# A change to a kernel

A Trainium2 kernel in raw Bass. Each change is traced through the code before it is run; then its result is given, and at the end why.

## The inputs

From the reference program:

~~~python
kernel_name = 'mk_recurrent_d2_jaxref_r8_8f3f67'
~~~

The reference program's inputs, by name, type and shape:

~~~text
L0_attn_w: float32 [4, 512, 128]
L0_attn_Wq: float32 [128, 128]
L0_attn_Wk: float32 [128, 128]
L0_attn_Wv: float32 [128, 128]
L0_attn_Wr: float32 [128, 128]
L0_attn_u_bias: float32 [16, 8]
L0_attn_v_bias: float32 [16, 8]
L0_ffn_w_gate: int32 [384, 128]
L0_ffn_w_up: int32 [384, 128]
L0_ffn_w_down: int32 [128, 384]
L1_attn_Wqkv: float32 [384, 128]
L1_attn_bqkv: float32 [384]
L1_attn_Wproj: float32 [128, 128]
L1_attn_bproj: float32 [128]
L1_ffn_Wr: float32 [128, 8]
L1_ffn_Wi: float32 [8, 128, 128]
L1_ffn_Wo: float32 [8, 128, 128]
~~~

## The kernel

This version passes the check below. Parts that the changes do not touch are left out, as marked.

~~~python
from contextlib import ExitStack
import numpy as np
import concourse.bass as bass
from concourse import mybir
from concourse.alu_op_type import AluOpType as ALU
ACT = mybir.ActivationFunctionType
AX = mybir.AxisListType
F32 = mybir.dt.float32
BF16 = mybir.dt.bfloat16
F16 = mybir.dt.float16
I32 = mybir.dt.int32
P = 128
NB, L, D = 4, 512, 128
H, DH = 16, 8
TPB = L // P
T = NB * TPB
HID = 384
E_CNT, TOPK = 8, 2
SCALE = 1.0 / float(np.sqrt(np.float32(DH)))
DEQ = 1.0 / 127.0
EPS = 1e-5
BIG = 1e30
G_TOP = 2.0 ** 14
P_TOP = 2.0 ** 12
SPLITS = 3
VW = SPLITS * (DH + 1)
ROWS = SPLITS * SPLITS * DH
T_LAG, LOW_LAG, V_LAG = 3, 4, 5
WIDE = L + P
WQ, WV, WK, WG, WU, WD, WI, WP, WQKV = 0, 1, 2, 3, 6, 9, 12, 20, 21
WBLOCKS = 24
QKVR = 3 * D + E_CNT
def tables():
    freq = (1.0 / 10000.0 ** (np.arange(0, D, 2, dtype=np.float64) / D)).astype(np.float32).astype(np.float64)
    f = np.repeat(freq, 2)[:, None]
    odd = (np.arange(D) % 2)[:, None]
    def waves(pos):
        return np.where(odd, np.cos(f * pos), np.sin(f * pos))
    key = np.arange(L, dtype=np.float64)[None, :]
    turn = f * (key - (L - 1))
    low = waves(key)
    up = waves(key - (2 * L - 1))
    cos_t = np.cos(turn)
    sin_t = np.where(odd, -np.sin(turn), np.sin(turn))
    rot = np.stack([np.concatenate([cos_t[:, c:c + L // 2], sin_t[:, c:c + L // 2]], 1) for c in (0, L // 2)], 1)
    mask = np.zeros((P, TPB, WIDE), np.float32)
    for tile in range(TPB):
        q = tile * P + np.arange(P)[:, None]
        k = np.arange(L)[None, :]
        bad = np.where(k < (tile + 1) * P, k > q, k < q + 2)
        mask[:, tile, :L][bad] = -BIG
        kd = tile * P + np.arange(P)[None, :]
        mask[:, tile, L:][kd < q + 2] = -BIG
    tri = np.tile((np.arange(E_CNT)[None, :] < np.arange(E_CNT)[:, None]).astype(np.float32).reshape(1, -1), (P, 1))
    last = np.zeros((P, T), np.float32)
    last[P - 1, TPB - 1::TPB] = BIG
    small = np.concatenate([np.eye(P, dtype=np.float32), tri, last], 1)
    def halves(a):
        hi = a.astype(np.float16)
        return np.stack([hi, (a - hi.astype(np.float64)).astype(np.float16)], 2)
    return {
# ... lines 62 to 66 left out
def build(nc, w, Wq, Wk, Wv, Wr, u_bias, v_bias, w_gate, w_up, w_down,
          Wqkv, bqkv, Wproj, bproj, Wr1, Wi, Wo, c_small, c_waves, c_rot, c_mask, out):
    ctx = ExitStack()
    with ctx:
        def sb(name, shape, dt=F32):
            return ctx.enter_context(nc.sbuf_tensor(name, shape, dt))
        def sem(name):
            return ctx.enter_context(nc.semaphore(name))
        qv_parts = nc.dram_tensor("qv_parts", (H, NB, SPLITS, DH, L), BF16, kind="Internal").ap()
        qu_parts = nc.dram_tensor("qu_parts", (H, NB, SPLITS, DH, L), BF16, kind="Internal").ap()
        k_parts = nc.dram_tensor("k_parts", (H, NB, 5, DH, L), BF16, kind="Internal").ap()
        wr_parts = nc.dram_tensor("wr_parts", (H, 5, DH, 2 * D), BF16, kind="Internal").ap()
# ... lines 79 to 91 left out
        small = sb("small", [P, P + E_CNT * E_CNT + T])
        ident = small[:, 0:P]
        tri = small[:, P:P + E_CNT * E_CNT]
        last_key = small[:, P + E_CNT * E_CNT:]
        waves = sb("waves", [P, 2, 2, L], F16)
        rot = sb("rot", [P, 2, L])
        mask = sb("mask", [P, TPB, WIDE])
        ub_col = sb("ub_col", [P, 1])
        vb_col = sb("vb_col", [P, 1])
        ub_row = sb("ub_row", [P, D])
        b_row = sb("b_row", [P, QKVR])
        bp_row = sb("bp_row", [P, D])
        arena = sb("arena", [P, 3 * NB * SPLITS * L // 2])
        parts = arena[:, :].bitcast(BF16).rearrange("p (a b s n) -> p a b s n", a=3, b=NB, s=SPLITS)
        qkv = arena[:, 0:T * QKVR].rearrange("p (t c) -> p t c", t=T)
        rest = sb("rest", [P, 2, L])
        v_parts = sb("v_parts", [P, T, H, VW], BF16)
        v_now = sb("v_now", [P, 2, D])
        norms = sb("norms", [P, 2])
        reach = sb("reach", [P, 1])
        sigma = sb("sigma", [P, 1])
        scale_in = sb("scale_in", [P, 1])
        scale_neg = sb("scale_neg", [P, 1])
        ones = sb("ones", [P, P])
        v_next = sb("v_next", [P, T, D])
        neg_s = sb("neg_s", [P, H, T])
        shift = sb("shift", [P, H, T])
        ffn = sb("ffn", [P, T, D])
        o_all = sb("o_all", [P, T, H, DH + 1])
        qu_st = sb("qu_st", [ROWS, 2, L], BF16)
        qv_st = sb("qv_st", [ROWS, 2, L], BF16)
        k_st = sb("k_st", [ROWS, 2, L], BF16)
        wr_st = sb("wr_st", [ROWS, 2 * D], BF16)
        work = sb("work", [P, 8708])
        def area(at, *shape):
            n = int(np.prod(shape))
            names = "abcd"[:len(shape)]
            return work[:, at:at + n].rearrange(f"p ({' '.join(names)}) -> p {' '.join(names)}",
                                                **dict(zip(names, shape)))
        turned_g = area(0, 2, L)
        g_sum = area(1024, 2, L // 2)
        s_sb = area(1536, 4, WIDE)
        prob = area(4096, 4, WIDE)
        probT = area(6656, 2, L).bitcast(F16).rearrange("p a (s n) -> p a s n", s=2)
        g_sb = area(7680, 2, 2 * L // 2 + 2).bitcast(F16).rearrange("p a (s n) -> p a s n", s=2)
        peak = sb("peak", [P, 2])
        pace = sb("pace", [P, 2])
        bank = [ctx.enter_context(nc.psum_tensor(f"bank{i}", [P, 2, 512], F32)) for i in range(4)]
        def B(i):
            return bank[i // 2][:, i % 2, :]
        in_x = [sem(f"in_x{i}") for i in range(2)]
        in_w0, in_wint, in_w1, in_small, in_tab, in_bias, in_b1 = (
            sem(n) for n in ("in_w0", "in_wint", "in_w1", "in_small", "in_tab", "in_bias", "in_b1"))
        block = ctx.enter_context(nc.Block())
        S = {}
        def s_(name):
            if name not in S:
                S[name] = sem(name)
            return S[name]
        names = ["cast", "g_sum", "norm_in", "norm", "reach_in", "reach", "sigma", "v_split", "hi_done", "dve_self", "sd", "xn_ready", "turned_a", "evac_v", "evac_a", "proj", "part1", "part_done",
                 "scr", "wr_done", "init", "tok", "vt", "qk", "neg", "gu", "th", "hT", "down", "th2", "ffn_ready",
                 "g_done", "g_rot", "g_ready", "scored", "maxed", "shifted", "exped", "merged", "turned", "evaced",
                 "pvd", "o_evac", "e1_in", "e1", "x2_ready", "sd2", "xn2", "turned_b", "evac_b", "qkvd", "qkvb",
                 "wcd", "wcb", "moed", "moes", "lmax", "lexp", "pmax", "pexp", "attn", "attnT", "attnTs", "pj",
                 "res", "gth", "fin", "stored"]
        for n in names:
            s_(n)
        ld = [sem(f"ld{i}") for i in range(2)]
        ldqv = [sem(f"ldqv{i}") for i in range(2)]
        ld_wr = sem("ld_wr")
        xr = w.rearrange("b (i p) c -> p (b i) c", p=P)
        outr = out.rearrange("b (i p) c -> p (b i) c", p=P)
        fills_a = [(0, "w", 0)] + [(i, "x", i - 1) for i in range(1, 5)] + [(i, "w", i - 4) for i in range(5, 10)]
        dve_fills = [f for f, _, _ in fills_a if f % 2 == 1]
        act_fills = [f for f, _, _ in fills_a if f % 2 == 0]
        def after_a(eng, f):
            if f % 2:
                eng.wait_ge(S["evac_v"], dve_fills.index(f) + 1)
            else:
                eng.wait_ge(S["evac_a"], act_fills.index(f) + 1)
        prod0 = area(0, T, D)
        tq = area(2048, 2, D)
        s_next = work[:, 2304:2560]
        th = area(2560, 3, L)
        hg = area(4096, 2, L)
        hTt = area(5120, 3, L)
        th2 = area(6656, 2, L)
        e1d = work[:, 0:H * T]
        e1 = work[:, 256:256 + H * T]
        num = area(512, 2, L)
        den = area(1536, 2, TPB * H)
        prod1 = area(2048, 2048)
        sc = area(4096, NB, NB, TPB * H)
        pr = area(5120, NB, NB, TPB * H)
        smax = area(6144, NB, TPB * H)
        ssum = area(6400, NB, TPB * H)
        gate = area(6656, T, E_CNT)
        rank = area(6784, T, E_CNT)
        rsum = area(6912, T)
        lg = area(6928, T, E_CNT)
        gt = area(2048, T, E_CNT * E_CNT)
        eq = area(3072, T, E_CNT * E_CNT)
        moe_tmp = area(2048, 2, E_CNT * D)
        attn = v_next
        attnT = ffn[:, :, :].rearrange("p t c -> p (t c)")
# ... lines 197 to 200 left out
        def _(sp):
# ... lines 202 to 215 left out
            def piece(scr, h, b, lo, hi):
                at = scr[h:h + 1, b] if isinstance(h, int) else scr[bass.ds(h, 1), b]
                return at[:, lo:hi].rearrange("a s d n -> (a s d) n")
            def load_qv(h, b, base):
                if base is not None:
                    sp.wait_ge(S["g_done"], base)
                for r in range(SPLITS):
                    rows = slice(r * SPLITS * DH, (r + 1) * SPLITS * DH)
                    sp.dma_start(qv_st[rows, b % 2, :], piece(qv_parts, h, b, 0, 3)).then_inc(ldqv[b % 2], 16)
            def load_quk(h, b, base):
                if base is not None:
                    sp.wait_ge(S["scored"], base)
                for r in range(SPLITS):
                    rows = slice(r * SPLITS * DH, (r + 1) * SPLITS * DH)
                    sp.dma_start(qu_st[rows, b % 2, :], piece(qu_parts, h, b, 0, 3)).then_inc(ld[b % 2], 16)
                    sp.dma_start(k_st[rows, b % 2, :], piece(k_parts, h, b, r, r + 3)).then_inc(ld[b % 2], 16)
            def load_wr(h, base):
                if base is not None:
                    sp.wait_ge(S["g_done"], base)
                at = wr_parts[h:h + 1] if isinstance(h, int) else wr_parts[bass.ds(h, 1)]
                for r in range(SPLITS):
                    rows = slice(r * SPLITS * DH, (r + 1) * SPLITS * DH)
                    sp.dma_start(wr_st[rows, :], at[:, r:r + 3].rearrange("a s d n -> (a s d) n")).then_inc(ld_wr, 16)
# ... lines 239 to 259 left out
        def _(pool):
# ... lines 261 to 279 left out
            for b in range(NB):
                for kind, (scr, n) in enumerate(((qv_parts, 3), (qu_parts, 3), (k_parts, 5))):
                    pool.wait_ge(S["part_done"], 2 + 3 * b + kind)
                    for s in range(n):
                        pool.dma_start(scr[:, b, s], parts[:, kind, b, s % 3, :]).then_inc(S["scr"], 16)
            def rotate(n, par, half, free):
                pool.wait_ge(S["g_rot"], n + 1)
                if free is not None:
                    pool.wait_ge(S["scored"], free)
                cols = slice(half * 256, half * 256 + 256)
                pool.tensor_tensor(g_sum[:, half, :], turned_g[:, half, 0:256], turned_g[:, half, 256:512],
                                   ALU.add).then_inc(S["g_sum"], 1)
                pool.tensor_tensor(g_sb[:, par, 0, cols], turned_g[:, half, 0:256], turned_g[:, half, 256:512],
                                   ALU.add).then_inc(S["g_sum"], 1)
                pool.wait_ge(S["g_sum"], 2 * n + 2)
                pool.tensor_tensor(g_sb[:, par, 1, cols], g_sum[:, half, :], g_sb[:, par, 0, cols],
                                   ALU.subtract).then_inc(S["g_ready"], 1)
            def merge(U, i):
                pool.wait_ge(S["exped"], U + 1)
                cols = slice(i * P, i * P + P)
                pool.tensor_tensor(prob[:, i, cols], prob[:, i, cols], prob[:, i, L:WIDE],
                                   ALU.add).then_inc(S["merged"], 1)
            def head(h, first, last):
                for b in range(NB):
                    for i in range(TPB):
                        if i in (1, 2) and not (last and b == NB - 1):
                            half = i - 1
                            n = h * 8 + 2 * (b + 1) + half
                            free = None if first and b == 0 else h * 16 + 4 * b
                            rotate(n, (b + 1) % 2, half, free)
                        merge(h * 16 + 4 * b + i, i)
            pool.wait_ge(S["ffn_ready"], NB)
            pool.memset(g_sb[:, :, :, L:], 0.0).then_inc(S["init"], 1)
            rotate(0, 0, 0, None)
            rotate(1, 0, 1, None)
            head(0, True, False)
            with pool.Fori(1, H - 1) as h:
                head(h, False, False)
            head(H - 1, False, True)
        @block.scalar
        def _(act):
# ... lines 321 to 325 left out
            for f, what, n in fills_a:
                if f % 2 == 0:
                    act.wait_ge(S["turned_a"], f + 1)
                    dst = wT[:, n * 512:(n + 1) * 512] if what == "w" else xnT[:, n * 512:(n + 1) * 512]
                    act.activation(dst, B(f % 8), ACT.Copy).then_inc(S["evac_a"], 1)
            act.wait_ge(in_w0, 64)
            act.wait_ge(S["cast"], 5)
            act.activation(wr_s[:, 0, :], wr_nat[:, :, :], ACT.Copy).then_inc(S["part1"], 1)
            act.wait_ge(S["sigma"], 1)
            for b in range(NB):
                for kind in range(3):
                    act.wait_ge(S["proj"], 2 * b + (1 if kind < 2 else 2))
                    src = B(2 * b + (kind == 2))
                    if kind < 2:
                        act.activation(parts[:, kind, b, 0, :], src, ACT.Identity,
                                       bias=(vb_col, ub_col)[kind][:, 0:1]).then_inc(S["part1"], 1)
                    else:
                        act.activation(parts[:, kind, b, 0, :], src, ACT.Copy).then_inc(S["part1"], 1)
            for t in range(T):
                act.wait_ge(S["tok"], t + 1)
                if t >= 2:
                    act.wait_ge(S["v_split"], t - 1)
                act.activation(v_now[:, t % 2, :], B(t % 8)[:, 128:256], ACT.Copy).then_inc(S["vt"], 1)
                act.activation(v_next[:, t, :], B(t % 8)[:, 256:384], ACT.Copy).then_inc(S["vt"], 1)
            for b in range(NB):
                for k in range(3):
                    j = 3 * b + k
                    act.wait_ge(S["gu"], j + 1)
                    if j >= 3:
                        act.wait_ge(S["hT"], j - 2)
                    act.activation(th[:, j % 3, :], B(2 * k), ACT.Tanh, scale=DEQ / 2).then_inc(S["th"], 1)
                act.wait_ge(S["down"], b + 1)
                if b >= 2:
                    act.wait_ge(S["ffn_ready"], b - 1)
                act.activation(th2[:, b % 2, :], B(6 + b % 2), ACT.Tanh, scale=DEQ ** 3 / 4).then_inc(S["th2"], 1)
            def evacuate(U, par, first):
                act.wait_ge(S["turned"], U + 1)
                if not first:
                    act.wait_ge(S["pvd"], U - 1)
                act.activation(probT[:, par, 0, :], B(4 + par), ACT.Copy, scale=P_TOP).then_inc(S["hi_done"], 1)
            def head(h, first):
                for b in range(NB):
                    for i in range(TPB):
                        u = 4 * b + i
                        U = h * 16 + u
                        act.wait_ge(S["shifted"], U + 1)
                        if not (first and u < 4):
                            act.wait_ge(S["turned"], U - 3)
                        bias = shift[:, h, u:u + 1] if isinstance(h, int) else shift[:, bass.ds(h, 1), u:u + 1]
                        act.activation(prob[:, i, :], s_sb[:, i, :], ACT.Exp, bias=bias,
                                       scale=scale_in[:, 0:1]).then_inc(S["exped"], 1)
                        if not (first and u < T_LAG):
                            evacuate(U - T_LAG, (u - T_LAG) % 2, first and u < T_LAG + 2)
            head(0, True)
            with act.Fori(1, H) as h:
                head(h, False)
            for back in range(T_LAG, 0, -1):
                evacuate(H * 16 - back, back % 2, False)
            act.wait_ge(S["e1_in"], 1)
            act.activation(e1, e1d, ACT.Exp).then_inc(S["e1"], 1)
            act.wait_ge(S["x2_ready"], T)
            act.activation(rstd[:, :], mean_var[:, :, 1], ACT.Sqrt, bias=eps_col[:, 0:1]).then_inc(S["sd2"], 1)
            for n in range(NB):
                act.wait_ge(S["turned_b"], n + 1)
                act.activation(xnT[:, n * L:(n + 1) * L], B(n), ACT.Copy).then_inc(S["evac_b"], 1)
            for n in range(2):
                act.wait_ge(S["wcd"], n + 1)
                act.activation(wc[:, 4 * n:4 * n + 4, :].rearrange("p e c -> p (e c)"), B(n), ACT.Copy).then_inc(S["wcb"], 1)
            act.wait_ge(S["lmax"], 1)
            act.activation(lg, lg, ACT.Exp).then_inc(S["lexp"], 1)
            act.wait_ge(S["pmax"], 1)
            act.activation(pr, sc, ACT.Exp, scale=SCALE).then_inc(S["pexp"], 1)
            for n in range(NB):
                act.wait_ge(S["attnT"], n + 1)
                act.activation(attnT[:, n * L:(n + 1) * L], B(n % 2), ACT.Copy).then_inc(S["attnTs"], 1)
            for n in range(NB):
                act.wait_ge(S["moes"], 4 * n + 4)
                act.activation(th_moe[:, n, :], moe[:, 4 * n:4 * n + 4, :].rearrange("p t c -> p (t c)"), ACT.Tanh,
                               scale=0.5).then_inc(S["gth"], 1)
        @block.vector
        def _(dve):
            c = [0]
            def link(ins):
                c[0] += 1
                ins.then_inc(S["qk"], 1)
                dve.wait_ge(S["qk"], c[0])
            dve.wait_ge(in_w0, 64)
            for k, src in enumerate((w_nat[:, WQ, :], wr_nat[:, 0, :])):
                dve.tensor_tensor_reduce(rest[:, k, 0:D], src, src, 1.0, 0.0, ALU.mult, ALU.add, norms[:, k:k + 1])\
                    .then_inc(S["norm_in"], 1)
            for half in range(2):
                dve.wait_ge(in_x[half], 16)
                for t in range(8 * half, 8 * half + 8):
                    dve.bn_stats(stats[:, t, :], x[:, t, :]).then_inc(S["dve_self"], 1)
            for t in range(T):
# ... lines 421 to 489 left out
                link(dve.tensor_copy(v2, vn))
                dve.tensor_tensor(v3, vn, v2, ALU.subtract).then_inc(S["v_split"], 1)
            dve.wait_ge(S["neg"], T)
            link(dve.tensor_reduce(s_next, prod0.rearrange("p t (h d) -> p (t h) d", d=DH), AX.X, ALU.add))
            dve.wait_ge(in_small, 16)
            link(dve.tensor_scalar(s_next, s_next, scale_neg[:, 0:1], None, ALU.mult))
            link(dve.tensor_tensor(neg_s[:, :, :].rearrange("p h t -> p t h"),
                                   s_next.rearrange("p (t h) -> p t h", h=H),
                                   last_key.unsqueeze(2).to_broadcast([P, T, H]), ALU.add))
            for b in range(NB):
                for k in range(3):
                    j = 3 * b + k
                    dve.wait_ge(S["th"], j + 1)
                    link(dve.scalar_tensor_tensor(out=hg[:, j % 2, :], in0=th[:, j % 3, :], scalar=1.0, in1=B(2 * k),
                                                  op0=ALU.add, op1=ALU.mult))
                    if b >= 1:
                        dve.wait_ge(S["down"], b)
                    dve.tensor_tensor(hTt[:, k, :], B(2 * k + 1), hg[:, j % 2, :], ALU.mult).then_inc(S["hT"], 1)
                dve.wait_ge(S["th2"], b + 1)
                dve.scalar_tensor_tensor(out=ffn[:, 4 * b:4 * b + 4, :].rearrange("p t c -> p (t c)"), in0=th2[:, b % 2, :],
                                         scalar=1.0, in1=B(6 + b % 2), op0=ALU.add, op1=ALU.mult).then_inc(S["ffn_ready"], 1)
            def rotate(n, half, first):
                dve.wait_ge(S["g_done"], n + 1)
                if not first:
                    dve.wait_ge(S["g_ready"], n - 1)
                dve.tensor_tensor(turned_g[:, half, :], B(6), rot[:, half, :], ALU.mult).then_inc(S["g_rot"], 1)
            def o_evacuate(h, b, n):
                dve.wait_ge(S["pvd"], 4 * n + 4)
                dst = o_all[:, 4 * b:4 * b + 4, h, :] if isinstance(h, int) else o_all[:, 4 * b:4 * b + 4, bass.ds(h, 1), :]
                src = B(7)[:, 0:4 * VW].rearrange("p (i s d) -> p i d s", i=4, s=SPLITS)
                if not isinstance(h, int):
                    dst = dst.rearrange("p i a d -> p i (a d)")
                dve.tensor_reduce(dst, src, AX.X, ALU.add).then_inc(S["o_evac"], 1)
            def low_half(U, par, first):
                dve.wait_ge(S["hi_done"], U + 1)
                dve.scalar_tensor_tensor(out=probT[:, par, 1, :], in0=B(4 + par), scalar=P_TOP, in1=probT[:, par, 0, :],
                                         op0=ALU.mult, op1=ALU.subtract).then_inc(S["evaced"], 1)
            def head(h, first, last):
                for b in range(NB):
                    for i in range(TPB):
                        u = 4 * b + i
                        U = h * 16 + u
                        par = u % 2
                        if i in (1, 2) and not (last and b == NB - 1):
                            rotate(h * 8 + 2 * (b + 1) + i - 1, i - 1, False)
                        if i == V_LAG - TPB and not (first and b < 2):
                            if b >= 2:
                                o_evacuate(h, b - 2, h * 4 + b - 2)
                            else:
                                o_evacuate(h - 1, b + 2, h * 4 + b - 2)
                        dve.wait_ge(S["scored"], U + 1)
                        if not (first and u < 4):
                            dve.wait_ge(S["exped"], U - 3)
                        dve.memset(pace[:, par:par + 1], 0.0)
                        dve.tensor_tensor_reduce(s_sb[:, i, :], bank[par][:, :, :].rearrange("p a c -> p (a c)")[:, 0:WIDE],
                                                 mask[:, i, :], 1.0, -3e38, ALU.add, ALU.max,
                                                 peak[:, par:par + 1]).then_inc(S["maxed"], 1)
                        if not (first and u < LOW_LAG):
                            low_half(U - LOW_LAG, (u - LOW_LAG) % 2, first)
                        dve.wait_ge(S["maxed"], U + 1)
                        if isinstance(h, int):
                            dst, oth = shift[:, h, u:u + 1], neg_s[:, h, u:u + 1]
                        else:
                            dst = shift[:, bass.ds(h, 1), u:u + 1].rearrange("p a c -> p (a c)")
                            oth = neg_s[:, bass.ds(h, 1), u:u + 1].rearrange("p a c -> p (a c)")
                        dve.scalar_tensor_tensor(out=dst, in0=peak[:, par:par + 1], scalar=scale_neg[:, 0:1], in1=oth,
                                                 op0=ALU.mult, op1=ALU.min).then_inc(S["shifted"], 1)
            dve.wait_ge(in_tab, 48)
            rotate(0, 0, True)
            rotate(1, 1, True)
            head(0, True, False)
            with dve.Fori(1, H - 1) as h:
                head(h, False, False)
            head(H - 1, False, True)
            o_evacuate(H - 1, NB - 2, H * 4 - 2)
            for back in range(LOW_LAG, 0, -1):
                low_half(H * 16 - back, back % 2, False)
            o_evacuate(H - 1, NB - 1, H * 4 - 1)
            link(dve.tensor_tensor(e1d, shift[:, :, :].rearrange("p h t -> p (h t)"),
                                   neg_s[:, :, :].rearrange("p h t -> p (h t)"), ALU.subtract))
            dve.sem_inc(S["e1_in"], 1)
            dve.wait_ge(S["e1"], 1)
            dve.wait_ge(S["o_evac"], NB * H)
            link(dve.tensor_scalar(e1, e1, P_TOP, None, ALU.mult))
            e1v = e1.rearrange("p (h t) -> p t h", h=H)
            for n in range(NB):
                ts = slice(4 * n, 4 * n + 4)
                nm = num[:, n % 2, :]
                nm4 = nm.rearrange("p (t h d) -> p t h d", t=4, h=H)
                dn = den[:, n % 2, :].rearrange("p (t h) -> p t h", h=H)
                link(dve.tensor_tensor(dn, o_all[:, ts, :, DH], e1v[:, ts, :], ALU.add))
                link(dve.reciprocal(dn, dn))
                for i in range(4):
                    t = 4 * n + i
                    row = nm4[:, i]
                    link(dve.tensor_tensor(row, v_next[:, t, :].rearrange("p (h d) -> p h d", d=DH),
                                           e1v[:, t, :].unsqueeze(2).to_broadcast([P, H, DH]), ALU.mult))
                    link(dve.tensor_tensor(row, o_all[:, t, :, 0:DH], row, ALU.add))
                    link(dve.tensor_tensor(row, row, dn[:, i, :].unsqueeze(2).to_broadcast([P, H, DH]), ALU.mult))
                link(dve.tensor_tensor(nm, nm, ffn[:, ts, :].rearrange("p t c -> p (t c)"), ALU.mult))
                xs = x[:, ts, :].rearrange("p t c -> p (t c)")
                link(dve.scalar_tensor_tensor(out=xs, in0=nm, scalar=DEQ ** 3 / 4, in1=xs, op0=ALU.mult, op1=ALU.add))
                for t in range(4 * n, 4 * n + 4):
                    link(dve.bn_stats(stats[:, t, :], x[:, t, :]))
                    dve.bn_aggr(mean_var[:, t, :], stats[:, t, :]).then_inc(S["x2_ready"], 1)
            dve.wait_ge(S["sd2"], 1)
            link(dve.reciprocal(rstd[:, :], rstd[:, :]))
            for t in range(T):
                dve.tensor_scalar(xn[:, t, :], x[:, t, :], mean_var[:, t, 0:1], rstd[:, t:t + 1],
                                  ALU.subtract, ALU.mult).then_inc(S["xn2"], 1)
# ... lines 600 to 624 left out
            for n in range(NB):
                qn = qkv[:, 4 * n:4 * n + 4, 0:D].unsqueeze(1).to_broadcast([P, NB, TPB, D])
                kn = qkv[:, :, D:2 * D].rearrange("p (m i) c -> p m i c", m=NB)
                link(dve.tensor_tensor(prod1.rearrange("p (m i c) -> p m i c", m=NB, i=TPB), qn, kn, ALU.mult))
                link(dve.tensor_reduce(sc[:, n, :, :].rearrange("p m x -> p (m x)"),
                                       prod1.rearrange("p (a d) -> p a d", d=DH), AX.X, ALU.add))
            link(dve.tensor_reduce(smax, sc.rearrange("p n m x -> p n x m"), AX.X, ALU.max))
            for n in range(NB):
                link(dve.tensor_tensor(sc[:, n], sc[:, n], smax[:, n, :].unsqueeze(1).to_broadcast([P, NB, TPB * H]), ALU.subtract))
            dve.sem_inc(S["pmax"], 1)
            dve.wait_ge(S["pexp"], 1)
            link(dve.tensor_reduce(ssum, pr.rearrange("p n m x -> p n x m"), AX.X, ALU.add))
            link(dve.reciprocal(ssum, ssum))
            for n in range(NB):
                link(dve.tensor_tensor(pr[:, n], pr[:, n], ssum[:, n, :].unsqueeze(1).to_broadcast([P, NB, TPB * H]), ALU.mult))
                vn = qkv[:, :, 2 * D:3 * D].rearrange("p t (h d) -> p t h d", d=DH)
                link(dve.tensor_tensor(prod1.rearrange("p (t h d) -> p t h d", t=T, h=H),
# ... lines 642 to 668 left out
        def _(pe):
# ... lines 670 to 673 left out
            for f, what, n in fills_a:
# ... lines 675 to 687 left out
                for j in range(4):
                    src = w_nat[:, 4 * n + j, :] if what == "w" else xn[:, 4 * n + j, :]
                    ins = pe.transpose(B(f % 8)[:, j * P:(j + 1) * P], src, ident)
                ins.then_inc(S["turned_a"], 1)
            for f in range(10):
                after_a(pe, f)
# ... lines 694 to 710 left out
            for b in range(NB):
# ... lines 712 to 718 left out
                if b >= 2:
                    pe.wait_ge(S["ffn_ready"], b - 1)
                for i in range(TPB):
                    for k in range(3):
                        ins = pe.matmul(B(6 + b % 2)[:, i * P:(i + 1) * P], hTt[:, k, i * P:(i + 1) * P],
                                        wT[:, (WD + k) * D:(WD + k + 1) * D], start=(k == 0), stop=(k == 2))
                ins.then_inc(S["down"], 1)
            def turn(n, par, half, first):
                if not first:
                    pe.wait_ge(S["g_rot"], n)
                cols = slice(half * 256, half * 256 + 256)
                pe.matmul(B(6)[:, 0:256], wr_st[:, 0:D], qv_st[:, par, cols], start=True, stop=True)
                pe.matmul(B(6)[:, 256:512], wr_st[:, D:2 * D], qv_st[:, par, cols], start=True, stop=True)\
                    .then_inc(S["g_done"], 1)
            def scores(U, par, spar, i, first):
                if not first:
                    pe.wait_ge(S["maxed"], U - 1)
                main, extra = bank[par][:, 0, :], bank[par][:, 1, 0:P]
                qu = qu_st[:, spar, i * P:(i + 1) * P]
                pe.matmul(main, qu, k_st[:, spar, :], start=True, stop=False)
                pe.matmul(extra, qu, k_st[:, spar, i * P:(i + 1) * P], start=True, stop=False)
                edge = (i + 1) * P
                for n, (pg, pw) in enumerate(((0, 0), (0, 1), (1, 0))):
                    g_low = g_sb[:, spar, pg, i * P:(i + 1) * P]
                    g_up = g_sb[:, spar, pg, i * P + 1:(i + 1) * P + 1]
                    done = n == 2
                    pe.matmul(main[:, 0:edge], g_low, waves[:, 0, pw, 0:edge], start=False, stop=(done and edge == L))
                    if edge < L:
                        pe.matmul(main[:, edge:L], g_up, waves[:, 1, pw, edge:L], start=False, stop=done)
                    ins = pe.matmul(extra, g_up, waves[:, 1, pw, i * P:edge], start=False, stop=done)
                ins.then_inc(S["scored"], 1)
            def transpose(U, par, i, first):
                pe.wait_ge(S["merged"], U + 1)
                if not first:
                    pe.wait_ge(S["evaced"], U - 1)
                for c in range(TPB):
                    ins = pe.transpose(B(4 + par)[:, c * P:(c + 1) * P], prob[:, i, c * P:(c + 1) * P], ident)
                ins.then_inc(S["turned"], 1)
            def values(U, h, u, n, first):
                b, i = u // 4, u % 4
                par = u % 2
                pe.wait_ge(S["evaced"], U + 1)
                if i == 0 and not first:
                    pe.wait_ge(S["o_evac"], n)
                for c in range(TPB):
                    if isinstance(h, int):
                        v = v_parts[:, 4 * b + c, h, :]
                    else:
                        v = v_parts[:, 4 * b + c, bass.ds(h, 1), :].rearrange("p a d -> p (a d)")
                    for half in range(2):
                        ins = pe.matmul(B(7)[:, i * VW:(i + 1) * VW], probT[:, par, half, c * P:(c + 1) * P], v,
                                        start=(c == 0 and half == 0), stop=(c == TPB - 1 and half == 1))
                ins.then_inc(S["pvd"], 1)
            def head(h, first, last):
                for b in range(NB):
                    for i in range(TPB):
                        u = 4 * b + i
                        U = h * 16 + u
                        if i in (0, 1) and not (last and b == NB - 1):
                            nb, nh = (b + 1, h) if b + 1 < NB else (0, h + 1)
                            if i == 0:
                                if nb == 0:
                                    pe.wait_ge(ld_wr, 48 * nh + 48)
                                pe.wait_ge(ldqv[nb % 2], 48 * (2 * nh + nb // 2 + 1))
                            turn(h * 8 + 2 * (b + 1) + i, nb % 2, i, False)
                        if i == 0:
                            pe.wait_ge(S["g_ready"], h * 8 + 2 * b + 2)
                            pe.wait_ge(ld[b % 2], 96 * (2 * h + b // 2 + 1))
                        scores(U, u % 2, b % 2, i, first and u < 2)
                        if not (first and u < T_LAG):
                            transpose(U - T_LAG, (u - T_LAG) % 2, (u - T_LAG) % 4, first and u < T_LAG + 2)
                        if u >= V_LAG:
                            values(U - V_LAG, h, u - V_LAG, h * 4 + (u - V_LAG) // 4, first and u < V_LAG + 4)
                        elif not first:
                            values(U - V_LAG, h - 1, 16 - V_LAG + u, h * 4 - 1, False)
            pe.wait_ge(S["ffn_ready"], NB)
            pe.wait_ge(in_tab, 48)
            pe.wait_ge(ld_wr, 48)
            pe.wait_ge(ldqv[0], 48)
            pe.wait_ge(S["init"], 8)
            turn(0, 0, 0, True)
            turn(1, 0, 1, False)
            head(0, True, False)
            with pe.Fori(1, H - 1) as h:
                head(h, False, False)
            head(H - 1, False, True)
            U = H * 16
            for k in range(V_LAG):
                if k < T_LAG:
                    transpose(U + k - T_LAG, (k - T_LAG) % 2, (k - T_LAG) % 4, False)
                u = 16 + k - V_LAG
                values(U + k - V_LAG, H - 1, u, (H - 1) * 4 + u // 4, False)
            for n in range(NB):
                pe.wait_ge(S["xn2"], 4 * n + 4)
                for i in range(4):
                    ins = pe.transpose(B(n)[:, i * P:(i + 1) * P], xn[:, 4 * n + i, :], ident)
                ins.then_inc(S["turned_b"], 1)
            for t in range(T):
                if t % 4 == 0:
                    pe.wait_ge(S["evac_b"], t // 4 + 1)
                if t >= 4:
                    pe.wait_ge(S["qkvb"], t - 3)
                else:
                    pe.wait_ge(S["evaced"], H * 16)
                    pe.wait_ge(S["o_evac"], H * NB)
                pe.matmul(B(4 + t % 4)[:, 0:QKVR], xnT[:, t * P:(t + 1) * P], wT[:, WQKV * D:], start=True, stop=True)\
                    .then_inc(S["qkvd"], 1)
            pe.wait_ge(in_w1, 80)
            for n in range(2):
                for j in range(4):
                    e = 4 * n + j
                    ins = pe.matmul(B(n)[:, j * D:(j + 1) * D], wT[:, (WI + e) * D:(WI + e + 1) * D], wo1[:, e, :],
                                    start=True, stop=True)
                ins.then_inc(S["wcd"], 1)
            pe.wait_ge(S["wcb"], 2)
            for n in range(NB):
                pe.wait_ge(S["attn"], n + 1)
                if n >= 2:
                    pe.wait_ge(S["attnTs"], n - 1)
                for i in range(4):
                    ins = pe.transpose(B(n % 2)[:, i * P:(i + 1) * P], attn[:, 4 * n + i, :], ident)
                ins.then_inc(S["attnT"], 1)
            for n in range(NB):
                pe.wait_ge(S["attnTs"], NB)
                for i in range(4):
                    t = 4 * n + i
                    ins = pe.matmul(B((2, 3, 0, 1)[n])[:, i * D:(i + 1) * D], attnT[:, t * P:(t + 1) * P],
                                    wT[:, WP * D:(WP + 1) * D], start=True, stop=True)
                ins.then_inc(S["pj"], 1)
            pe.wait_ge(S["qkvb"], T)
            for t in range(T):
                if t >= 2:
                    pe.wait_ge(S["moes"], t - 1)
                for a in range(2):
                    ins = pe.matmul(bank[2 + t % 2][:, a, :], xnT[:, t * P:(t + 1) * P],
                                    wc[:, 4 * a:4 * a + 4, :].rearrange("p e c -> p (e c)"), start=True, stop=True)
                ins.then_inc(S["moed"], 1)
_INS = ["L0_attn_w", "L0_attn_Wq", "L0_attn_Wk", "L0_attn_Wv", "L0_attn_Wr", "L0_attn_u_bias", "L0_attn_v_bias",
        "L0_ffn_w_gate", "L0_ffn_w_up", "L0_ffn_w_down", "L1_attn_Wqkv", "L1_attn_bqkv", "L1_attn_Wproj",
        "L1_attn_bproj", "L1_ffn_Wr", "L1_ffn_Wi", "L1_ffn_Wo"]
def kernel(**inputs):
# ... lines 860 to 862 left out
    from concourse.bass_utils import run_bass_kernel_spmd as _run
    nc = _bacc.Bacc("TRN2", target_bir_lowering=False, num_devices=1)
    arrays, args = {}, []
    for name, a in [(n, inputs[n]) for n in _INS] + list(tables().items()):
        a = _np.ascontiguousarray(a)
        arrays[f"in_{name}"] = a
        args.append(nc.dram_tensor(f"in_{name}", a.shape, _mybir.dt.from_np(a.dtype), kind="ExternalInput").ap())
    out = nc.dram_tensor("out", (NB, L, D), _mybir.dt.float32, kind="ExternalOutput").ap()
# ... lines 871 to 874 left out
~~~

## The check

Each version is built for the chip and then run in the instruction-level simulator with its race detector on. The run must end, and the outputs must be finite and agree with the reference within bounds. A version can fail by a data race, a semaphore race, a deadlock, NaN or inf, wrong values, a read of memory that it has not written, or a refusal by the build. The simulator fills memory that was never written with NaN and refuses most reads of bytes that still belong to an earlier tile. The race detector takes semaphore waits and drains, with what follows from them, as order. Queue order serves between TensorE's matmuls and transposes, except in the row-tile case below; on another engine it does not order a compute instruction's write after an earlier compute instruction's read, whatever the distance. It also counts as data races, when nothing orders them, two engines on one PSUM bank and 32-partition quadrant, reads included; two matmuls from different row tiles of one tiling mode into one bank and quadrant; and two Pool instructions in which different Q7 cores both read or both write the same 16 partitions, the cores being counted from each operand's start partition. A wait on an engine's compute instruction covers its earlier compute instructions. Most reads of SBUF or PSUM bytes last written under another tensor's name are refused, padding included.

## Change 1, to the kernel above

~~~diff
--- before.py
+++ after.py
@@ -25,7 +25,7 @@
 SPLITS = 3
 VW = SPLITS * (DH + 1)
 ROWS = SPLITS * SPLITS * DH
-T_LAG, LOW_LAG, V_LAG = 3, 4, 5
+T_LAG, HI_LAG, LOW_LAG, V_LAG = 4, 5, 6, 7
 WIDE = L + P
 WQ, WV, WK, WG, WU, WD, WI, WP, WQKV = 0, 1, 2, 3, 6, 9, 12, 20, 21
 WBLOCKS = 24
@@ -122,7 +122,7 @@
         qv_st = sb("qv_st", [ROWS, 2, L], BF16)
         k_st = sb("k_st", [ROWS, 2, L], BF16)
         wr_st = sb("wr_st", [ROWS, 2 * D], BF16)
-        work = sb("work", [P, 8708])
+        work = sb("work", [P, 9732])
         def area(at, *shape):
             n = int(np.prod(shape))
             names = "abcd"[:len(shape)]
@@ -132,8 +132,8 @@
         g_sum = area(1024, 2, L // 2)
         s_sb = area(1536, 4, WIDE)
         prob = area(4096, 4, WIDE)
-        probT = area(6656, 2, L).bitcast(F16).rearrange("p a (s n) -> p a s n", s=2)
-        g_sb = area(7680, 2, 2 * L // 2 + 2).bitcast(F16).rearrange("p a (s n) -> p a s n", s=2)
+        probT = area(6656, 4, L).bitcast(F16).rearrange("p a (s n) -> p a s n", s=2)
+        g_sb = area(8704, 2, 2 * L // 2 + 2).bitcast(F16).rearrange("p a (s n) -> p a s n", s=2)
         peak = sb("peak", [P, 2])
         pace = sb("pace", [P, 2])
         bank = [ctx.enter_context(nc.psum_tensor(f"bank{i}", [P, 2, 512], F32)) for i in range(4)]
@@ -358,29 +358,29 @@
                 if b >= 2:
                     act.wait_ge(S["ffn_ready"], b - 1)
                 act.activation(th2[:, b % 2, :], B(6 + b % 2), ACT.Tanh, scale=DEQ ** 3 / 4).then_inc(S["th2"], 1)
-            def evacuate(U, par, first):
+            def high_half(U, u, first):
                 act.wait_ge(S["turned"], U + 1)
                 if not first:
-                    act.wait_ge(S["pvd"], U - 1)
-                act.activation(probT[:, par, 0, :], B(4 + par), ACT.Copy, scale=P_TOP).then_inc(S["hi_done"], 1)
+                    act.wait_ge(S["pvd"], U - 3)
+                act.activation(probT[:, u % 4, 0, :], B(4 + u % 2), ACT.Copy, scale=P_TOP).then_inc(S["hi_done"], 1)
             def head(h, first):
                 for b in range(NB):
                     for i in range(TPB):
                         u = 4 * b + i
                         U = h * 16 + u
+                        if not (first and u < HI_LAG):
+                            high_half(U - HI_LAG, (u - HI_LAG) % 4, first and u < HI_LAG + 4)
                         act.wait_ge(S["shifted"], U + 1)
                         if not (first and u < 4):
                             act.wait_ge(S["turned"], U - 3)
                         bias = shift[:, h, u:u + 1] if isinstance(h, int) else shift[:, bass.ds(h, 1), u:u + 1]
                         act.activation(prob[:, i, :], s_sb[:, i, :], ACT.Exp, bias=bias,
                                        scale=scale_in[:, 0:1]).then_inc(S["exped"], 1)
-                        if not (first and u < T_LAG):
-                            evacuate(U - T_LAG, (u - T_LAG) % 2, first and u < T_LAG + 2)
             head(0, True)
             with act.Fori(1, H) as h:
                 head(h, False)
-            for back in range(T_LAG, 0, -1):
-                evacuate(H * 16 - back, back % 2, False)
+            for back in range(HI_LAG, 0, -1):
+                high_half(H * 16 - back, -back % 4, False)
             act.wait_ge(S["e1_in"], 1)
             act.activation(e1, e1d, ACT.Exp).then_inc(S["e1"], 1)
             act.wait_ge(S["x2_ready"], T)
@@ -520,9 +520,9 @@
                 if not isinstance(h, int):
                     dst = dst.rearrange("p i a d -> p i (a d)")
                 dve.tensor_reduce(dst, src, AX.X, ALU.add).then_inc(S["o_evac"], 1)
-            def low_half(U, par, first):
+            def low_half(U, u):
                 dve.wait_ge(S["hi_done"], U + 1)
-                dve.scalar_tensor_tensor(out=probT[:, par, 1, :], in0=B(4 + par), scalar=P_TOP, in1=probT[:, par, 0, :],
+                dve.scalar_tensor_tensor(out=probT[:, u % 4, 1, :], in0=B(4 + u % 2), scalar=P_TOP, in1=probT[:, u % 4, 0, :],
                                          op0=ALU.mult, op1=ALU.subtract).then_inc(S["evaced"], 1)
             def head(h, first, last):
                 for b in range(NB):
@@ -545,7 +545,7 @@
                                                  mask[:, i, :], 1.0, -3e38, ALU.add, ALU.max,
                                                  peak[:, par:par + 1]).then_inc(S["maxed"], 1)
                         if not (first and u < LOW_LAG):
-                            low_half(U - LOW_LAG, (u - LOW_LAG) % 2, first)
+                            low_half(U - LOW_LAG, (u - LOW_LAG) % 4)
                         dve.wait_ge(S["maxed"], U + 1)
                         if isinstance(h, int):
                             dst, oth = shift[:, h, u:u + 1], neg_s[:, h, u:u + 1]
@@ -561,9 +561,10 @@
             with dve.Fori(1, H - 1) as h:
                 head(h, False, False)
             head(H - 1, False, True)
-            o_evacuate(H - 1, NB - 2, H * 4 - 2)
             for back in range(LOW_LAG, 0, -1):
-                low_half(H * 16 - back, back % 2, False)
+                low_half(H * 16 - back, -back % 4)
+                if back == TPB + 1:
+                    o_evacuate(H - 1, NB - 2, H * 4 - 2)
             o_evacuate(H - 1, NB - 1, H * 4 - 1)
             link(dve.tensor_tensor(e1d, shift[:, :, :].rearrange("p h t -> p (h t)"),
                                    neg_s[:, :, :].rearrange("p h t -> p (h t)"), ALU.subtract))
@@ -756,7 +757,6 @@
                 ins.then_inc(S["turned"], 1)
             def values(U, h, u, n, first):
                 b, i = u // 4, u % 4
-                par = u % 2
                 pe.wait_ge(S["evaced"], U + 1)
                 if i == 0 and not first:
                     pe.wait_ge(S["o_evac"], n)
@@ -766,7 +766,7 @@
                     else:
                         v = v_parts[:, 4 * b + c, bass.ds(h, 1), :].rearrange("p a d -> p (a d)")
                     for half in range(2):
-                        ins = pe.matmul(B(7)[:, i * VW:(i + 1) * VW], probT[:, par, half, c * P:(c + 1) * P], v,
+                        ins = pe.matmul(B(7)[:, i * VW:(i + 1) * VW], probT[:, i, half, c * P:(c + 1) * P], v,
                                         start=(c == 0 and half == 0), stop=(c == TPB - 1 and half == 1))
                 ins.then_inc(S["pvd"], 1)
             def head(h, first, last):
~~~

### Trace

1. The hunks, in order.
   - Constants: T_LAG 3→4, new HI_LAG 5, LOW_LAG 4→6, V_LAG 5→7.
   - `work` grows from 8708 to 9732 floats per partition.
   - `probT` gets 4 slots at 6656, and `g_sb` moves to 8704.
   - ACT: `evacuate` becomes `high_half`, with slot `u % 4`, bank `4 + u % 2` and `pvd` wait U-3. It is issued before the exp of the step at lag 5, and its tail runs over 5 units.
   - DVE: `low_half` takes slot `u % 4`. Its call in the head uses lag 6.
   - DVE tail: `o_evacuate(H - 1, NB - 2, H * 4 - 2)` moves from before the `low_half` loop to inside it, after `back == TPB + 1`.
   - PE: `values` drops `par` and reads `probT[:, i, ...]`.

2. Areas. `probT` takes 4*512 = 2048 floats, 6656 to 8704. `g_sb` takes 2*514 = 1028 floats, 8704 to 9732, exactly the new end. `work` grows by 4096 bytes per partition. Several allocations are left out, so the total cannot be formed. The slots overlay `th2` (6656 to 7680), whose last DVE read increments `ffn_ready`. The first `high_half` follows `turned`, and PE starts the attention after `pe.wait_ge(S["ffn_ready"], NB)`. This overlay is closed. The fp16 views keep the widths they had.

3. Can `high_half(V)` overwrite a `probT` slot still being read? Slot V%4 was last read by `values(V-4)`. The wait is `pvd` >= V-3, which counts units 0 to V-4. For V=4 that is `pvd` >= 1, and `values(0)` supplies it. The flag `first and u < HI_LAG + 4` skips only V = 0 to 3, which have no earlier owner. `values` uses `i = u // 4`'s remainder `u % 4`, the same slot. Heads are 16 units long, so U%4 equals u%4. In the tail, `-back % 4` for back=5 gives 3, and unit 251 % 4 = 3. This matches.

4. Can ACT, DVE and PE meet on banks 4 and 5? `transpose(V)` writes B(4+V%2) after `evaced` >= V-1, so `low_half(V-2)` is done. `low_half(V)` waits for `hi_done` >= V+1, so the ACT read is over before the DVE read. `high_half(V)` waits for `turned` >= V+1. Each bank passes PE → ACT → DVE → PE, and no two engines are on it at once.

5. Does the steady loop progress? At step U, PE runs `scores(U)`, `transpose(U-4)`, `values(U-7)`. DVE runs the max of U, then `low_half(U-6)`. ACT runs `high_half(U-5)`, then exp(U).
   - `transpose(U-4)` needs `evaced` >= U-5, thus `low_half(U-6)`. DVE reaches it after the max of U, whose scores PE issued earlier in the same step.
   - `low_half(U-6)` needs `high_half(U-6)`, ACT step U-1, which needs `transpose(U-6)`, PE step U-2.
   - exp(U) needs `turned` >= U-3, thus `transpose(U-4)`, PE step U, which does not depend on exp(U). Its `merged` >= U-3 comes from Pool's merge of U-4.
   - `values(U-7)` needs `low_half(U-7)`, DVE step U-1.
   
   No cycle arises in the loop.

6. `o_evacuate` in the loop now sits at i = V_LAG - TPB = 3. Take first head, b=2, u=11. It waits for `pvd` >= 4, given by `values(3)` at PE step 10. PE step 10 needs `transpose(6)`, which needs `low_half(4)`, DVE step 10. That is before the `o_evacuate` of step 11, so it is satisfied. PE step 11 runs `values(4)` with i=0 and waits for `o_evac` >= 1, which DVE posts at the start of step 11. For a middle head at u=3, `values` gets unit 16-7+3 = 12 of head h-1 with n = 4h-1. The needed evacuations are through group 2 of h-1, a count of 4h-1. DVE supplies it at step u=3 with `o_evacuate(h-1, 2, 4h-2)`. This agrees.

7. The tail, with H*16 = 256. After the loop DVE has done `low_half` through unit 255-6 = 249, so `evaced` = 250. PE has done `transpose` through 251 and `values` through 248, so `pvd` = 249. DVE's remaining order is:
   - back=6: `low_half(250)`, `evaced` 251
   - back=5: `low_half(251)`, `evaced` 252, then `o_evacuate(15, 2, 62)`, which waits for `pvd` >= 4*62+4 = 252
   - back=4: `low_half(252)`, and so on.

8. PE's tail, `if k < T_LAG` first and `values` second:
   - k=0: `transpose(252)` waits for `evaced` >= 251, met by back=6. `values(249)` waits for `evaced` >= 250, met. `pvd` 250.
   - k=1: `transpose(253)` waits for `evaced` >= 252, met by back=5. `values(250)` gives `pvd` 251.
   - k=2: `transpose(254)` waits for `evaced` >= 253. `values(251)` would give `pvd` 252, but stands after it.

9. Can `evaced` reach 253 before `values(251)`? Only `low_half` increments `evaced`, and the 253rd increment is `low_half(252)` at back=4. In DVE's program this stands behind `dve.wait_ge(S["pvd"], 252)`. Only `values` increments `pvd`, and the 252nd increment is unit 251, i.e. 256+k-7 with k=2. In PE's program that stands behind `pe.wait_ge(S["evaced"], U - 1)` with U=254. A waiting engine does not pass its own earlier wait. ACT cannot help: `high_half(252)` waits for `turned` >= 253, met after k=0, and posts only `hi_done`. Pool posts `merged`, which is not the missing count. PE holds `evaced` >= 253 and DVE holds `pvd` >= 252 for ever.

10. The arithmetic of the cycle rechecked: TPB+1 = 5 and 256-5 = 251, so the evacuation is placed as soon as the data of `values(251)` is ready. That satisfies the `evaced` >= 252 of `values(251)` itself, but not the transpose issued ahead of it. In the loop's pattern `o_evacuate` falls at offset 3, after the low half at offset 2 (unit 252). The tail puts it one low half earlier. With the old lags the tail was sound: `values(251)` was at k=0 behind `transpose(253)`, needing `evaced` >= 252, which the old loop had reached through unit 255-4 = 251.

11. Weighing. Slot reuse, bank hand-offs and the loop's dependencies are closed by the waits traced in steps 3 to 6. The tail cycle depends only on program order and counts, so every schedule that reaches it should stop there. The unseen SBUF total leaves a small chance of a refusal. The forecast is a hang at the end of the last head: PE before `transpose(254)`, DVE inside `o_evacuate` for group 62.

Verdict before the run: it deadlocks (chance of passing: 3 in 100).

### Result

The version deadlocked.

~~~text
DeadlockException: Deadlock detected!
simulate(): machine quiescent with 36 timeline(s) still parked — deadlock:
  core 0 I-1132: parked on SemWait { wait: SyncWait { sync_type: semaphore, id: 148, ant_name: Some("turned"), wait_mode: sem_ge_imm, wait_value: Some(255), wait_reg: None }, receive_overhead_ns: 4 }
  core 0 I-2314: parked on SemWait { wait: SyncWait { sync_type: semaphore, id: 150, ant_name: Some("pvd"), wait_mode: sem_ge_imm, wait_value: Some(252), wait_reg: None }, receive_overhead_ns: 7 }
  core 0 I-269: parked on SemWait { wait: SyncWait { sync_type: semaphore, id: 175, ant_name: Some("fin"), wait_mode: sem_ge_imm, wait_value: Some(4), wait_reg: None }, receive_overhead_ns: 0 }
  core 0 I-4511: parked on SemWait { wait: SyncWait { sync_type: semaphore, id: 149, ant_name: Some("evaced"), wait_mode: sem_ge_imm, wait_value: Some(253), wait_reg: None }, receive_overhead_ns: 29 }
[cut]
~~~

## Trying a fix

Step 9 found this. The evaced 253 line is PE before `transpose(254)`; pvd 252 is DVE in `o_evacuate` for group 62; turned 255 is ACT in `high_half(254)`, a follower. `low_half(252)`, at `back == TPB`, must precede that evacuation.

~~~diff
--- before.py
+++ after.py
@@ -564,5 +564,5 @@
             for back in range(LOW_LAG, 0, -1):
                 low_half(H * 16 - back, -back % 4)
-                if back == TPB + 1:
+                if back == TPB:
                     o_evacuate(H - 1, NB - 2, H * 4 - 2)
             o_evacuate(H - 1, NB - 1, H * 4 - 1)
~~~

`low_half(252)` now posts `evaced` 253 first, so `transpose(254)` and `values(251)` run and `pvd` reaches 252. The evacuation posts `o_evac` 63, which `values(252)` awaits before reusing B(7). `transpose(255)` gets `evaced` 254 from `low_half(253)`. Slot counts and the final `pvd` 256 also agree. The build passed, so SBUF fits. A race that the hang hid, or a left-out user of the enlarged `work`, is the remaining small risk. Chance of passing: 93 in 100.

The patched version passed the check.

The run confirms the patched wait order under the race detector; the patched version was not run on a chip. The patch cures the cycle with no added wait and gives up only the group 62 evacuation ahead of `low_half(252)`. The cause's "must precede that evacuation" is too strong: PE could instead issue `values(251)` ahead of `transpose(254)` in its tail. No other printed place needs the same mend.

## Why change 1 failed

The rule is that a wait placed between two increments must not need work which its partner engine issues behind a wait on the second increment or a later one. It comes from the wait counts and each engine's program order. Before the change, the loop had already posted what the transpose ahead of `values(251)` needed. A chip would likely hang too (not run): the Trainium skill's page on debugging hangs names an unsatisfiable set of semaphore waits as a cause.

The trace in hindsight. Step 9 decided the case, on the counts of steps 7 and 8, and these hold. Step 10 also named the misplaced half: the loop's pattern puts the evacuation after unit 252, and the patched version passed with that order restored.

Step 2 left the SBUF total open because allocations are left out; the kernel was built and simulated, so it fitted.

To carry over. When pipeline lags change, rerun the drain code after the loop by itself: list each engine's remaining waits in program order with semaphore values, and check that no wait placed ahead of an increment needs work which the partner engine issues behind a wait on that increment.
